# A change to a kernel

A Trainium2 kernel in raw Bass. Each change is traced through the code before it is run; then its result is given, and at the end why.

## The inputs

The reference program's inputs, by name, type and shape:

~~~text
x: float32 [3125, 128]
src: int32 [103125]
dst: int32 [103125]
edge_attr_32: float32 [103125, 32]
edge_weight: float32 [103125]
L0_gnn_W: float32 [32, 128]
L0_gnn_b: float32 [32]
L0_gnn_att_src: float32 [4, 32]
L0_gnn_att_dst: float32 [4, 32]
L2_gnn_w_in: float32 [128, 64]
L2_gnn_b_in: float32 [64]
L2_gnn_w_f1: float32 [32, 64]
L2_gnn_b_f1: float32 [64]
L2_gnn_w_f2: float32 [64, 64]
L2_gnn_b_f2: float32 [64]
L2_gnn_w_o1: float32 [64, 128]
L2_gnn_b_o1: float32 [128]
L2_gnn_w_o2: float32 [128, 128]
L2_gnn_b_o2: float32 [128]
L3_gnn_WQ: float32 [128, 128]
L3_gnn_bQ: float32 [128]
L3_gnn_WK: float32 [128, 128]
L3_gnn_bK: float32 [128]
L3_gnn_WV: float32 [128, 128]
L3_gnn_bV: float32 [128]
L3_gnn_WO: float32 [128, 128]
L3_gnn_bO: float32 [128]
L3_gnn_W1: float32 [128, 128]
L3_gnn_b1: float32 [128]
L3_gnn_W2: float32 [128, 128]
L3_gnn_b2: float32 [128]
L3_gnn_ln1_g: float32 [128]
L3_gnn_ln1_b: float32 [128]
L3_gnn_ln2_g: float32 [128]
L3_gnn_ln2_b: float32 [128]
~~~

## The kernel

This version passes the check below. Parts that the changes do not touch are left out, as marked.

~~~python
from contextlib import ExitStack
import math
import concourse.bass as bass
from concourse import mybir
F32 = mybir.dt.float32
BF16 = mybir.dt.bfloat16
F16 = mybir.dt.float16
I16 = mybir.dt.int16
I32 = mybir.dt.int32
U32 = mybir.dt.uint32
ALU = mybir.AluOpType
ACT = mybir.ActivationFunctionType
RMAX = bass.bass_isa.ReduceOp.max
RADD = bass.bass_isa.ReduceOp.add
# ... lines 15 to 17 left out
P = 128
N = 3125
D = 128
E = 103125
NCH = 7
CH = 448
NP = NCH * CH
HALF = NP // 2
NB = 112
NBLK = NP // NB
# ... lines 28 to 30 left out
G = 13
BODY = 2 * G
# ... lines 33 to 36 left out
R = 32
F2 = 64
NH = 8
HD = D // NH
SUB = 4
SUBS = [(k, min(SUB, G - k)) for k in range(0, G, SUB)]
NSUB = len(SUBS)
BODY_SUBS = [(b, s, k0, kn) for b in range(2) for s, (k0, kn) in enumerate(SUBS)]
def sub_at(i, n):
    return i + n // len(BODY_SUBS), BODY_SUBS[n % len(BODY_SUBS)]
ROWM = F2 + 1
GE = G * P
EPS = 1e-5
LOG2 = float(math.log(2.0))
# ... lines 51 to 56 left out
STEPS = [
# ... lines 58 to 61 left out
def ln_steps(n):
    return [f"{n}_mean", f"{n}_center", f"{n}_square", f"{n}_var", f"{n}_std", f"{n}_recip", f"{n}_out"]
def table_steps(n):
    return [f"{n}_{s}{q}" for q in range(NBLK // NCH) for s in ("mm", "cp")]
STEPS += ln_steps("ln0") + ["whT_mm", "whT_cp"] + table_steps("ta") + table_steps("tw")
STEPS += ["passA", "cnt_cp", "logit_pad", "logit_leaky", "logit_max", "logit_all", "logit_neg", "logit_exp",
# ... lines 68 to 74 stand in the diff
STEPS += ln_steps("ln4") + ["g1", "w1_mm", "w1_relu", "w2_mm", "w2_add"] + ln_steps("ln5") + ["g2", "x4"]
STEPS += [f"fin_{s}{q}" for q in range(NBLK // NCH) for s in ("mm", "cp")]
AT = {name: n + 1 for n, name in enumerate(STEPS)}
def build(nc, t, out):
    ctx = ExitStack()
    with ctx:
        def sb(name, shape, dt):
            return ctx.enter_context(nc.sbuf_tensor(name, shape, dt))
        def sem(name):
            return ctx.enter_context(nc.semaphore(name))
# ... lines 85 to 87 left out
        tab_2 = nc.dram_tensor("tab_2", (NP, F2), F32).ap()
# ... lines 89 to 92 left out
        acc = ctx.enter_context(nc.psum_tensor("acc", [P, NCH, 512], F32))
# ... lines 94 to 97 left out
        hT = sb("hT", [P, NP], F32)
        va = sb("va", [P, NP], F32)
        vb = sb("vb", [P, NP], F32)
# ... lines 101 to 112 left out
        gb = sb("gb", [P, 2, G, D], F32)
# ... lines 114 to 126 left out
        lk = gb[:, :, :, :].rearrange("p a k f -> p (a k f)")[:, 0:TILES * H0]
# ... lines 128 to 140 left out
        idx_a = sb("idx_a", [P, 2, G], I32)
        idx_b = sb("idx_b", [P, 2, G], I32)
        onehot = sb("onehot", [P, 2, NP], BF16)
        alpha = sb("alpha", [P, G * H0], F32)
# ... lines 145 to 152 stand in the diff
        place_f = ed[:, TILES:2 * TILES]
        halves = ed[:, 2 * TILES:4 * TILES].bitcast(F16)
        blk_of, rank, mask, sums = (halves[:, n * TILES:(n + 1) * TILES] for n in range(4))
        mask_off = ed[:, 3 * TILES:4 * TILES]
        blk_at = cnt[:, 2 * G * ROWM + P:]
        counts, offs, total, first_of = (blk_at[:, n * NBLK:(n + 1) * NBLK] for n in range(4))
# ... lines 159 to 162 left out
        more = blk_at[:, 4 * NBLK + 7 * NG:]
# ... lines 164 to 175 left out
        ohT = va[:, 0:G * P]
        ohT_m = [hT[:, n * SUB * P:(n + 1) * SUB * P] for n in range(4)]
        WB = G // 2 + 1
        def win_rows(b, c0, width):
            return gb[:, b, 0, c0:c0 + width]
        def win_rows_q(b):
            return va[:, G * P + b * D:G * P + (b + 1) * D]
# ... lines 183 to 189 left out
        def turned_m(n):
            return acc[:, 6, :].bitcast(BF16)[:, n * SUB * P:(n + 1) * SUB * P]
        iota_i = vb[:, :].bitcast(I32)
        iota_h = sb("iota_h", [P, NP], F16)
        ident = sb("ident", [P, P], F32)
# ... lines 195 to 197 left out
        ones_row = sb("ones_row", [1, P], F32)
# ... lines 199 to 204 left out
        zrec = sb("zrec", [P, NH], F32)
        zhm = sb("zhm", [P, NH], F32)
        w0 = sb("w0", [O0, D], F32)
        w0T = sb("w0T", [D, O0], F32)
# ... lines 209 to 216 stand in the diff
        SQ = ["WQ", "WK", "WV", "WO", "W1", "W2"]
        rows = sb("rows", [1, O0 + 2 * F2 + 3 * D], F32)
        ROW = {}
        at = 0
        for name, width in (("L0_gnn_b", O0), ("L2_gnn_b_in", F2), ("L2_gnn_b_f2", F2),
                            ("L3_gnn_bQ", D), ("L3_gnn_bK", D), ("L3_gnn_bV", D)):
            ROW[name] = rows[0:1, at:at + width]
            at += width
        COLS = ["L0_gnn_b", "L2_gnn_b_f1", "L2_gnn_b_o1", "L2_gnn_b_o2", "L3_gnn_bO", "L3_gnn_b1", "L3_gnn_b2",
                "L3_gnn_ln1_g", "L3_gnn_ln1_b", "L3_gnn_ln2_g", "L3_gnn_ln2_b"]
        cols = sb("cols", [P, len(COLS)], F32)
        def col(name):
            n = COLS.index(name)
            k = t[name].shape[0]
            return cols[0:k, n:n + 1]
        node_step = sem("node_step")
# ... lines 233 to 250 left out
        flt_T = sem("flt_T")
        flt_Tc = sem("flt_Tc")
        flt_h = sem("flt_h")
        flt_abs = sem("flt_abs")
        flt_exp = sem("flt_exp")
        flt_ln = sem("flt_ln")
        flt_hid = sem("flt_hid")
        flt_W = sem("flt_W")
# ... lines 259 to 264 stand in the diff
        rows_sent = [sem("rows_sent0"), sem("rows_sent1")]
        SENT = 16 * G * ITERS
        def heads(ap):
            return ap.rearrange("p (t h) -> p t h", h=H0)
        e4h, lkh = heads(e4), heads(lk)
        def e4h_at(tile):
            return heads(ed[:, bass.ds(tile * H0, G * H0)])
# ... lines 272 to 279 left out
        def msg_narrow(b):
            return srows[:, b, :, 0:F2]
        def res_of(m):
            f = m.shape[2]
# ... lines 284 to 286 left out
        def parts_narrow(b):
            both = parts[:, b, 0, :].rearrange("p (k f) -> p k f", f=D)
            return [both[:, :, 0:F2], both[:, :, F2:D], parts[:, b, 1, 0:G * F2].rearrange("p (k f) -> p k f", f=F2)]
        class Pass:
            def __init__(self, q, gathers=True, parts=True, local=False, scores=0, scatters=True, loads=False):
# ... lines 292 to 295 left out
                if gathers or loads:
# ... lines 297 to 321 left out
        pE = Pass("E", gathers=False, loads=True)
# ... lines 323 to 325 left out
        FULL = N // NB
        REST = N - FULL * NB
        LASTQ = NBLK // NCH - 1
        def begin(eng, name):
            if AT[name] > 1:
                eng.wait_ge(node_step, AT[name] - 1)
        def dram_tab(table):
            return table.rearrange("(b p) f -> p b f", p=NB)
        xv = t["x"]
        loads = [(tabs[:, 0:FULL, :], xv[0:FULL * NB, :].rearrange("(b p) f -> p b f", p=NB)),
# ... lines 336 to 348 stand in the diff
            sp.wait_ge(pads_set, 2)
            for dst_ap, src_ap in loads:
                sp.dma_start(dst_ap, src_ap).then_inc(loaded, 16)
            whole = (IB - 1) * P
            last = TILES - 1 - whole
            for name, staged, after, pads in (("dst", stage_i, None, 2), ("src", stage_i, "dst_f", 3),
                                              ("edge_weight", stage_f, "src_copy", 4)):
                if after:
                    sp.wait_ge(node_step, AT[after])
# ... lines 358 to 369 left out
            def store(table, width, stage, c0=0):
                sp.wait_ge(node_step, AT[stage])
                sp.dma_start(dram_tab(table)[:, :, c0:c0 + width], tabs[:, :, 0:width]).then_inc(tab_done, 16)
            def window_bases(i):
                _, bases = nc.values_load_multi_w_load_instructions(
                    grp_row[0:1, bass.ds(i * 2, 2)], engines=[SP_ENGINE], min_val=0, max_val=NP - P,
                    skip_runtime_bounds_check_because="groups() keeps the windows among the nodes")
                return bases
            def window_load(q, i, b, bases, table, c0, width, rows):
                sp.wait_ge(q.rows_used, i * 2 + (b + 1))
                sp.dma_start(rows, table[bass.ds(bases[b], P), c0:c0 + width])\
# ... lines 381 to 387 left out
            sp.wait_ge(cov_ready, 1)
            sp.wait_ge(tab_done, 16)
            with sp.If(sp.value_load(covered[0:1, 0:1], min_val=0, max_val=1)):
                window_rows(pA, tab_a, H0, H0, lambda b: win_rows(b, 0, H0))
# ... lines 392 to 408 stand in the diff
                    if local:
                        window_load(pM, i, b, bases, tab_2, 0, F2, win_rows(b, F2, F2))
                bases = window_bases(0) if local else None
                for b in range(2):
# ... lines 413 to 430 left out
            begin(sp, "passE")
            for b in range(2):
                sp.wait_ge(rows_sent[b], SENT)
            with sp.Fori(0, ITERS) as i:
                for b in range(2):
                    sp.wait_ge(pE.taken, i * 2 + (b + 1))
                    sp.dma_start(srows[:, b, :, :].rearrange("p k f -> p (k f)"),
                                 tab_m[bass.ds(i * (BODY * P) + b * GE, GE), :].rearrange("(p k) f -> p (k f)", k=G))\
# ... lines 439 to 445 left out
            sp.wait_ge(node_step, AT[f"fin_cp{LASTQ}"])
# ... lines 447 to 451 left out
        def _(pool):
# ... lines 453 to 457 left out
            link(nc.gpsimd.memset(ident[:, :], 0.0))
            link(nc.gpsimd.affine_select(out=ident[:, :], in_=ident[:, :], compare_op=ALU.not_equal, fill=1.0,
# ... lines 460 to 465 left out
            nc.gpsimd.iota(iota_i, pattern=[[1, NP]], base=-HALF, channel_multiplier=0).then_inc(node_step, 1)
            def gather(q, tables):
                pool.sem_inc(q.taken, 2)
                with pool.Fori(0, ITERS) as i:
                    for b in range(2):
                        pool.wait_ge(q.taken, i * 2 + (b + 1))
                        pool.nop(nofuse=True)
                        for table, idx, staged, buf, width in tables:
                            nc.gpsimd.tensor_copy(staged[:, b, :], idx[:, bass.ds(i * BODY + b * G, G)])\
# ... lines 475 to 477 left out
                        for k in range(G):
                            for table, idx, staged, buf, width in tables:
                                nc.gpsimd.indirect_dma_start(
                                    buf[:, b, k, 0:width], None, table[:, :],
                                    bass.IndirectOffsetOnAxis(ap=staged[:, b, k:k + 1].bitcast(U32), axis=0))\
                                    .then_inc(q.gathered[b], 16)
            begin(pool, "win_flag")
            nc.gpsimd.partition_all_reduce(colred[:, 1:2], colred[:, 0:1], P, RMAX).then_inc(node_step, 1)
            begin(pool, "grp_all")
            nc.gpsimd.partition_all_reduce(grp_ends_all, grp_ends, P, RMAX).then_inc(node_step, 1)
            by_src, by_dst = (src_idx, idx_a), (dst_idx, idx_b)
            pool.wait_ge(tab_done, 16)
            pool.wait_ge(node_step, AT["keys"])
# ... lines 491 to 493 left out
            with pool.Else():
                gather(pA, [(tab_a, *by_src, ga, 2 * H0), (tab_a, *by_dst, gb, 2 * H0)])
            begin(pool, "logit_all")
            nc.gpsimd.partition_all_reduce(colred[:, 1:2], colred[:, 0:1], P, RMAX).then_inc(node_step, 1)
# ... lines 498 to 502 left out
            begin(pool, "before")
            link(nc.gpsimd.memset(before, 1.0))
            nc.gpsimd.affine_select(out=before, in_=before, compare_op=ALU.is_ge, fill=0.0, base=-1,
                                    pattern=[[1, P]], channel_multiplier=-1).then_inc(node_step, 1)
# ... lines 507 to 518 left out
            def send(i, b, staged):
                pool.wait_ge(flt_m, i * len(BODY_SUBS) + (b * NSUB + 1))
                pool.nop(nofuse=True)
                nc.gpsimd.tensor_copy(place_g[:, b, :], place_i[:, bass.ds(i * BODY + b * G, G)])\
# ... lines 523 to 525 left out
                for s, (k0, kn) in enumerate(SUBS):
# ... lines 527 to 529 left out
                    for k in range(k0, k0 + kn):
                        nc.gpsimd.indirect_dma_start(
                            tab_m[:, :], bass.IndirectOffsetOnAxis(ap=place_g[:, b, k:k + 1].bitcast(U32), axis=0),
                            mrows[:, b, k, :], None).then_inc(rows_sent[b], 16)
            begin(pool, "filters")
# ... lines 535 to 549 left out
            begin(pool, "passE")
# ... lines 551 to 554 left out
            with pool.Else():
                gather(pF, [(tab_kv, *by_src, ga, 2 * D), (tab_q, *by_dst, gb, D)])
            begin(pool, "z_all")
            nc.gpsimd.partition_all_reduce(zall[:, :], zsum[:, :], P, RADD).then_inc(node_step, 1)
        @block.scalar
        def _(act):
            def stage(name, *args, **kw):
                begin(act, name)
                nc.scalar.activation(*args, **kw).then_inc(node_step, 1)
            def layernorm(n):
                stage(f"{n}_square", vb[:, :], va[:, :], ACT.Square)
                stage(f"{n}_std", nodes(vb[:, :]), acc[:, :, 0:CH], ACT.Sqrt, bias=eps_col[:, 0:1])
            def table(n, width, done):
                for r in range(LASTQ + 1):
# ... lines 569 to 571 left out
                    nc.scalar.activation(tabs[:, r * NCH:(r + 1) * NCH, 0:width], acc[0:NB, :, 0:width], ACT.Copy)\
                        .then_inc(node_step, 1)
            def turn_copy(q, i, b, s):
                k0, k1 = (0, WB) if s == 0 else (WB, G)
                act.wait_ge(q.turned, i * 4 + (b * 2 + s + 1))
                act.wait_ge(q.rows_used, i * 2 + (b + 2))
                nc.scalar.activation(ohT[:, k0 * P:k1 * P], small_bf()[:, 0:(k1 - k0) * P], ACT.Copy)\
                    .then_inc(q.turned_sb, 1)
            def split(q, i, b, source, widths):
                g1 = i * 2 + (b + 1)
                first, second = widths(b)[0:2]
                act.wait_ge(q.msg, g1)
                act.wait_ge(q.oh_used, i * BODY + (b * G + CREDIT - G))
                nc.scalar.activation(first, source(b), ACT.Copy).then_inc(q.part1, 1)
                act.wait_ge(q.rest1, g1)
                nc.scalar.activation(second, res_of(source(b)), ACT.Copy).then_inc(q.part2, 1)
            layernorm("ln0")
            stage("whT_cp", nodes(va[0:O0, :]), acc[0:O0, :, 0:CH], ACT.Identity, bias=col("L0_gnn_b"))
# ... lines 590 to 598 left out
            stage("cnt_cp", nodes(cnt[:, :]), acc[:, :, 0:CH], ACT.Copy)
            stage("logit_exp", e4, e4, ACT.Exp, bias=colred[:, 2:3])
            stage("exp_b1", exp_parts[:, :, 0:H0], e4h, ACT.Copy)
            stage("exp_b2", exp_parts[:, :, H0:2 * H0], lkh, ACT.Copy)
# ... lines 603 to 609 left out
            with act.Fori(0, ITERS) as i:
                for b in range(2):
                    act.wait_ge(pD.gathered[b], pD.have_rows(i))
                    act.wait_ge(pD.oh_used, i * BODY + (b * G + CREDIT - G))
                    nc.scalar.activation(parts_wide(b)[0], ga[:, b, :, 0:D], ACT.Copy).then_inc(pD.part1, 1)
                    act.wait_ge(pD.rest1, i * 2 + (b + 1))
                    nc.scalar.activation(parts_wide(b)[1], res_of(msg_wide(b)), ACT.Copy).then_inc(pD.part2, 1)
            layernorm("ln2")
            table("t2", F2, 3)
# ... lines 619 to 636 stand in the diff
                    nc.scalar.activation(e, e, ACT.Ln, bias=1.0).then_inc(flt_ln, 1)
                    if not last or n + 2 < len(BODY_SUBS):
                        attr_copy(i, n + 2, local)
            def all_filters(local):
# ... lines 641 to 643 left out
                with act.Fori(0, ITERS - 1) as i:
                    filters(i, False, local)
                filters(ITERS - 1, True, local)
# ... lines 647 to 650 left out
            begin(act, "passE")
            with act.Fori(0, ITERS) as i:
                for b in range(2):
                    act.wait_ge(pE.gathered[b], (i + 1) * 16)
                    act.wait_ge(pE.oh_used, i * BODY + (b * G + CREDIT - G))
                    nc.scalar.activation(parts_narrow(b)[0], msg_narrow(b), ACT.Copy).then_inc(pE.part1, 1)
                    act.wait_ge(pE.rest1, i * 2 + (b + 1))
                    nc.scalar.activation(parts_narrow(b)[1], res_of(msg_narrow(b)), ACT.Copy).then_inc(pE.part2, 1)
            stage("agg_cp", nodes(va[:, :]), acc[:, :, 0:CH], ACT.Copy)
            b_o1 = col("L2_gnn_b_o1")
            stage("o1_relu", nodes(va[:, :]), acc[:, :, 0:CH], ACT.Relu, bias=b_o1)
            stage("o1_abs", nodes(vb[:, :]), acc[:, :, 0:CH], ACT.Abs, bias=b_o1)
            stage("o1_exp", vb[:, :], vb[:, :], ACT.Exp, scale=-1.0)
            stage("o1_ln", vb[:, :], vb[:, :], ACT.Ln, bias=1.0)
# ... lines 665 to 669 left out
            def local_copies(i, b, first, end):
                for n, (b_, k0, k) in enumerate(BODY_LOCALS):
                    if b * NLB + first <= n < b * NLB + end:
                        act.wait_ge(pF.local, i * len(BODY_LOCALS) + (n + 1))
                        nc.scalar.activation(gb[:, b, k0:k0 + k, :], local_q(k).rearrange("p (k f) -> p k f", f=D),
                                             ACT.Copy).then_inc(local_sb, 1)
            def edges_F(i, last, local):
                for b in range(2):
# ... lines 678 to 683 left out
                    first, second, _ = parts_wide(b)
                    act.wait_ge(pF.msg, g1)
                    act.wait_ge(pF.oh_used, i * BODY + (b * G + CREDIT - G))
                    nc.scalar.activation(first, msg_wide(b), ACT.Copy).then_inc(pF.part1, 1)
# ... lines 688 to 691 left out
                    nc.scalar.activation(second, res_of(msg_wide(b)), ACT.Copy).then_inc(pF.part2, 1)
# ... lines 693 to 707 left out
            stage("w1_relu", nodes(va[:, :]), acc[:, :, 0:CH], ACT.Relu, bias=col("L3_gnn_b1"))
# ... lines 709 to 711 left out
        def _(dve):
            def step(ins):
                ins.then_inc(node_step, 1)
            def split(q, i, b, source, widths, between=None):
                g1 = i * 2 + (b + 1)
                first, second, third = widths(b)
                dve.wait_ge(q.part1, g1)
                nc.vector.tensor_tensor(res_of(source(b)), source(b), first, ALU.subtract).then_inc(q.rest1, 1)
# ... lines 720 to 727 left out
            def onehot_tile(q, i, n, key):
                dve.wait_ge(q.oh_used, i * BODY + (n - 1 + CREDIT))
                nc.vector.tensor_scalar(onehot[:, n % 2, :], iota_h[:, :], key[:, bass.ds(i * BODY + n, 1)], None,
# ... lines 731 to 760 left out
            def windows():
# ... lines 762 to 766 left out
                first, last, ca, cb, lim, base_a, base_b, off = (wtmp[:, j, :] for j in range(8))
# ... lines 768 to 800 left out
            def groups():
# ... lines 802 to 824 left out
                dve.sem_inc(node_step, 1)
            def onehots_grp(before, i, b, slot):
                g1 = i * 2 + (b + 1 + before)
                nc.vector.tensor_scalar(grp_key[:, :], dst_key[:, bass.ds(i * BODY + b * G, G)],
                                        grp_base[:, bass.ds(i * 2 + b, 1)], None, ALU.subtract).then_inc(grp_keyed, 1)
# ... lines 830 to 849 left out
            for name, array, pads, n_in in (("dst", dstf, 0.0, 1), ("src", srcf, 0.0, 2), ("w", ew[:, :], None, 3)):
# ... lines 851 to 854 left out
                else:
                    step(nc.vector.tensor_copy(stage_f[:, :, :], stage_i[:, :, :]))
                    if name == "dst":
                        dve.wait_ge(node_step, AT["dst_f"])
# ... lines 859 to 900 left out
            def edges_A_all():
                with dve.Fori(0, ITERS) as i:
                    for b in range(2):
                        dve.wait_ge(pA.gathered[b], pA.have_rows(i, 2))
                        dve.nop(nofuse=True)
                        nc.vector.tensor_tensor(e4h_at(i * BODY + b * G), ga[:, b, :, 0:H0], gb[:, b, :, H0:2 * H0],
# ... lines 907 to 926 left out
            with dve.Fori(0, ITERS) as i:
                for b in range(2):
                    g1 = i * 2 + (b + 1)
                    first = i * BODY + b * G
                    dve.wait_ge(pB.oh_used, i * 2 + (b + 1))
                    dve.nop(nofuse=True)
                    nc.vector.tensor_tensor(onehot_of_blk, iota_w[:, 0:NBLK].unsqueeze(1).broadcast_to([P, G, NBLK]),
                                            src_blk[:, bass.ds(first, G)].unsqueeze(2).broadcast_to([P, G, NBLK]),
                                            ALU.is_equal).then_inc(pB.part3, 1)
                    nc.vector.tensor_tensor(onehot_low(b), iota_h[:, 0:NB].unsqueeze(1).broadcast_to([P, G, NB]),
                                            src_low[:, bass.ds(first, G)].unsqueeze(2).broadcast_to([P, G, NB]),
# ... lines 938 to 940 left out
                    nc.vector.tensor_tensor(
                        exp_by_block(b), onehot_of_blk.unsqueeze(3).broadcast_to([P, G, NBLK, 3 * H0]),
                        exp_parts[:, bass.ds(first, G), :].unsqueeze(2).broadcast_to([P, G, NBLK, 3 * H0]),
                        ALU.mult).then_inc(pB.oh_ready, 1)
                    dve.wait_ge(pB.oh_ready, g1)
            den_parts = acc[0:NB, 0, 0:NBLK * 3 * H0].rearrange("p (j s h) -> p j s h", s=3, h=H0)
# ... lines 947 to 978 left out
            step(nc.vector.tensor_tensor(nodes(xT[:, :]), nodes(xT[:, :]), acc[:, :, 0:CH], ALU.add))
            layernorm("ln1", xT[:, :], True)
            begin(dve, "passD")
            def edges_D(targets):
                with dve.Fori(0, ITERS) as i:
                    for b in range(2):
                        g1 = i * 2 + (b + 1)
                        first, second, third = parts_wide(b)
                        dve.wait_ge(pD.part1, g1)
                        nc.vector.tensor_tensor(res_of(msg_wide(b)), ga[:, b, :, 0:D], first, ALU.subtract)\
# ... lines 989 to 997 left out
            begin(dve, "mean_recip")
            step(nc.vector.reciprocal(cnt[:, :], cnt[:, :]))
            begin(dve, "mean_mul")
            step(nc.vector.tensor_tensor(nodes(va[:, :]), nodes(cnt[:, :]), acc[:, :, 0:CH], ALU.mult))
# ... lines 1002 to 1007 stand in the diff
                ins.then_inc(place_step, 1)
                dve.wait_ge(place_step, placed[0])
            link(nc.vector.tensor_scalar(blk_of, src_idx[:, :], float(NB), None, ALU.is_ge))
            for j in range(2, NBLK):
# ... lines 1012 to 1015 left out
            for j in range(NBLK):
# ... lines 1017 to 1019 left out
                nc.vector.tensor_copy(counts[:, j:j + 1], sums[:, TILES - 1:TILES])
                link(nc.vector.tensor_tensor(rank, rank, mask, ALU.add))
            begin(dve, "counts")
            step(nc.vector.tensor_scalar(place_f, rank, -1.0, None, ALU.add))
            begin(dve, "places")
# ... lines 1025 to 1043 left out
            for w, blk in enumerate((blk_a, blk_b)):
# ... lines 1045 to 1057 left out
            begin(dve, "filters")
            def messages(i, first, last, local):
                for b in range(2):
                    if not first:
                        dve.wait_ge(rows_sent[b], i * (16 * G))
                        dve.nop(nofuse=True)
                    nc.vector.tensor_copy(mrows[:, b, :, F2], src_key[:, bass.ds(i * BODY + b * G, G)])
                    for s, (k0, kn) in enumerate(SUBS):
                        n1 = i * (2 * NSUB) + (b * NSUB + s + 1)
                        if local and s == 1 and not (last and b == 1):
# ... lines 1068 to 1075 stand in the diff
                        dve.nop(nofuse=True)
                        if local:
                            def by_tile(x):
                                return x.rearrange("p (k f) -> p k f", f=F2)
                            rows = mrows[:, b, k0:k0 + kn, 0:F2]
                            nc.vector.tensor_tensor(
                                rows, by_tile(small[:, s % 2 * SUB * F2:(s % 2 * SUB + kn) * F2]),
                                ew[:, bass.ds(i * BODY + (b * G + k0), kn)].unsqueeze(2).broadcast_to([P, kn, F2]),
                                ALU.mult).then_inc(flt_weighted, 1)
                            dve.wait_ge(flt_weighted, n1)
                            nc.vector.tensor_tensor(rows, rows, by_tile(acc[:, 4 + s % 2, 0:kn * F2]), ALU.mult)\
                                .then_inc(flt_m, 1)
                            continue
                        for j in range(kn):
                            k = k0 + j
                            ins = nc.vector.scalar_tensor_tensor(
                                out=mrows[:, b, k, 0:F2], in0=acc[:, 4 + s % 2, j * F2:(j + 1) * F2],
                                scalar=ew[:, bass.ds(i * BODY + (b * G + k), 1)], in1=ga[:, b, k, 0:F2],
# ... lines 1094 to 1110 left out
            dve.sem_inc(node_step, 1)
            begin(dve, "passE")
            def parts_E(i, b):
                g1 = i * 2 + (b + 1)
                first, second, third = parts_narrow(b)
                dve.wait_ge(pE.part1, g1)
                nc.vector.tensor_tensor(res_of(msg_narrow(b)), msg_narrow(b), first, ALU.subtract)\
# ... lines 1118 to 1121 left out
            def edges_E():
                with dve.Fori(0, ITERS) as i:
                    for b in range(2):
                        dve.wait_ge(pE.gathered[b], (i + 1) * 16)
                        for w, base in enumerate((base_sa, base_sb)):
                            ins = nc.vector.tensor_scalar(key_s[:, w, :], srows[:, b, :, F2],
                                                          base[:, bass.ds(i * 2 + b, 1)], None, ALU.subtract)
# ... lines 1129 to 1138 left out
            def edges_E_all():
                with dve.Fori(0, ITERS) as i:
                    for b in range(2):
                        dve.wait_ge(pE.gathered[b], (i + 1) * 16)
                        parts_E(i, b)
                        for k in range(G):
                            n = b * G + k
                            dve.wait_ge(pE.oh_used, i * BODY + (n - 1 + CREDIT))
                            ins = nc.vector.tensor_scalar(onehot[:, n % 2, :], iota_h[:, :], srows[:, b, k, F2:F2 + 1],
# ... lines 1148 to 1155 left out
            step(nc.vector.scalar_tensor_tensor(out=va[:, :], in0=va[:, :], scalar=-LOG2, in1=vb[:, :],
                                                op0=ALU.add, op1=ALU.add))
            begin(dve, "x3")
            step(nc.vector.scalar_tensor_tensor(out=nodes(xT[:, :]), in0=acc[:, :, 0:CH], scalar=col("L2_gnn_b_o2"),
# ... lines 1160 to 1162 left out
            def products(i, b, local):
# ... lines 1164 to 1166 left out
                nc.vector.tensor_tensor(msg[:, :].rearrange("p (k f) -> p k f", f=D), gb[:, b, :, :],
# ... lines 1168 to 1238 left out
        def _(pe):
            mm = nc.tensor.matmul
            acc_row = acc[:, :, :].rearrange("p c n -> p (c n)")
            def dense(name, w, x):
# ... lines 1243 to 1245 left out
                ins.then_inc(node_step, 1)
# ... lines 1247 to 1249 left out
            def table(n, x, w, bias=None):
                for r in range(LASTQ + 1):
# ... lines 1252 to 1261 left out
                    ins.then_inc(node_step, 1)
# ... lines 1263 to 1265 left out
            def close_acc(rows_out):
                for c in range(NCH):
                    ins = mm(acc[0:rows_out, c, 0:CH], zero_bf[:, 0:rows_out], zero_bf[:, :], start=False, stop=True)
                ins.then_inc(node_step, 1)
# ... lines 1270 to 1304 left out
            def turn(q, before, i, b):
                pe.wait_ge(grp_hot, i * 2 + (b + 1 + before))
# ... lines 1307 to 1333 left out
            def windows_F():
                def q_of_dst(i, b):
# ... lines 1336 to 1339 left out
                    for n, (b_, k0, kn) in enumerate(BODY_LOCALS):
# ... lines 1341 to 1343 left out
                        for k in range(k0, k0 + kn):
                            ins = mm(local_q(LB)[:, (k - k0) * D:(k - k0 + 1) * D], ohT[:, k * P:(k + 1) * P],
# ... lines 1346 to 1382 left out
            def narrow(b, k):
                return [parts[:, b, 0, k * D:(k + 1) * D], parts[:, b, 1, k * F2:(k + 1) * F2]]
            begin(pe, "x_T")
            pe.wait_ge(loaded, LOADED)
            for blk in range(NBLK):
                j = blk % BPC
                ins = nc.tensor.transpose(acc[:, blk // BPC, j * NB:(j + 1) * NB], tabs[:, blk, :], ident[0:NB, 0:NB])
            ins.then_inc(node_step, 1)
            for name, staged in (("dst_T", stage_f), ("ka_T", va), ("kb_T", vb), ("src_T", stage_f), ("w_T", stage_f)):
# ... lines 1392 to 1394 left out
                for j in range(IB):
                    ins = nc.tensor.transpose(acc[:, j, 0:P], staged[:, j, :], ident[:, :])
                ins.then_inc(node_step, 1)
            begin(pe, "wT_T")
            nc.tensor.transpose(small[0:O0, 0:2 * H0], att[:, :], ident[0:2 * H0, 0:2 * H0])
            nc.tensor.transpose(small[:, 64:64 + O0], w0[:, :], ident[0:O0, 0:O0]).then_inc(node_step, 1)
            layernorm("ln0", xT)
            dense("whT_mm", w0T[:, :], hT)
            table("ta", va[0:O0, :], attT[:, :])
            table("tw", hT, w0T[:, :], ROW["L0_gnn_b"])
            scatter("passA", counting, P, pA, pA, windows_A)
            begin(pe, "passB")
            den_acc = acc[0:NB, 0, 0:NBLK * 3 * H0]
            mm(den_acc, zero_bf[:, 0:NB], zero_bf[:, 0:NBLK * 3 * H0], start=True, stop=False)
            pe.sem_inc(pB.oh_used, 2)
            with pe.Fori(0, ITERS) as i:
                for b in range(2):
                    pe.wait_ge(pB.oh_ready, i * 2 + (b + 1))
                    for k in range(G):
                        ins = mm(den_acc, onehot_low(b)[:, k, :], exp_by_block(b)[:, k, :, :].rearrange("p j s -> p (j s)"),
                                 start=False, stop=False)
                    ins.then_inc(pB.oh_used, 1)
            mm(den_acc, zero_bf[:, 0:NB], zero_bf[:, 0:NBLK * 3 * H0], start=False, stop=True).then_inc(node_step, 1)
            scatter("passC", wide, P, pC, pC, lambda: in_windows(pC, wide))
            layernorm("ln1", xT)
            table("th", hT, None)
            scatter("passD", wide, P, pD, pD, lambda: in_windows(pD, wide))
            layernorm("ln2", xT)
            table("t2", hT, w_in[:, :], ROW["L2_gnn_b_in"])
            begin(pe, "counts_mm")
            mm(small[:, 0:NBLK], before, counts, start=True, stop=True)
            mm(small[:, P:P + NBLK], avg[:, :], counts, start=True, stop=True).then_inc(node_step, 1)
            def attr_T(i, n, local):
                i, (b, s, k0, kn) = sub_at(i, n)
                if s == 0:
                    pe.wait_ge(attr_in[b], (i + 1) * (16 * (b + 1)))
                    if local:
                        pe.wait_ge(grp_hot, i * 2 + (b + 1 + GRP_M))
                if local:
# ... lines 1434 to 1450 stand in the diff
                if local:
                    if s == 0:
                        pe.wait_ge(pM.rows_in[b], (i + 1) * 16)
                    for j in range(kn):
                        at = (n % 2 * SUB + j) * F2
                        ins = mm(small[:, at:at + F2], ohT_m[n % 4][:, j * P:(j + 1) * P], win_rows(b, F2, F2),
# ... lines 1457 to 1466 stand in the diff
                    if not last or n + 1 < len(BODY_SUBS):
                        attr_hidden(i, n + 1)
                    if not last or n + 2 < len(BODY_SUBS):
                        attr_T(i, n + 2, local)
                    attr_filter(i, n, local)
            begin(pe, "filters")
            def all_filters(local):
                attr_T(0, 0, local)
                attr_hidden(0, 0)
                attr_T(0, 1, local)
# ... lines 1477 to 1482 stand in the diff
            with pe.Else():
                all_filters(False)
            begin(pe, "passE")
            open_acc(P)
            pe.sem_inc(pE.oh_used, CREDIT)
            with pe.If(pe.value_load(covered_s[0:1, 0:1], min_val=0, max_val=1)):
                with pe.Fori(0, ITERS) as i:
                    _, offs = nc.values_load_multi_w_load_instructions(
                        blk_offs[0:1, bass.ds(i * 4, 4)], engines=[PE_ENGINE], min_val=0, max_val=NCH * BPSUM - NB,
                        skip_runtime_bounds_check_because="blocks of nodes by their number")
                    for b in range(2):
                        pe.wait_ge(pE.oh_ready, i * 2 + (b + 1))
                        pe.wait_ge(pE.part3, i * 2 + (b + 1))
                        for k in range(G):
                            for st in narrow(b, k):
                                for w in range(2):
                                    ins = mm(acc_row[0:st.shape[1], bass.ds(offs[2 * b + w], NB)], st,
# ... lines 1500 to 1504 left out
            dense("o1_mm", w_o1[:, :], va)
            dense("o2_mm", w_o2[:, :], va)
            layernorm("ln3", xT)
            for n, name in ((0, "tq"), (1, "tk"), (2, "tv")):
                table(name, hT, wsq[:, n, :], ROW["L3_gnn_b" + "QKV"[n]])
            scatter("passF", wide, P, pF, pF, windows_F)
            dense("wo_mm", wsq[:, 3, :], va)
            layernorm("ln4", hT)
            dense("w1_mm", wsq[:, 4, :], hT)
            dense("w2_mm", wsq[:, 5, :], va)
            layernorm("ln5", hT)
            table("fin", xT, None)
_INS = ['x', 'src', 'dst', 'edge_attr_32', 'edge_weight', 'L0_gnn_W', 'L0_gnn_b', 'L0_gnn_att_src', 'L0_gnn_att_dst',
 'L2_gnn_w_in', 'L2_gnn_b_in', 'L2_gnn_w_f1', 'L2_gnn_b_f1', 'L2_gnn_w_f2', 'L2_gnn_b_f2', 'L2_gnn_w_o1',
# ... lines 1519 to 1521 left out
def kernel(**inputs):
# ... lines 1523 to 1528 left out
    for name in _INS:
        a = _np.ascontiguousarray(inputs[name])
        arrays[f"in_{name}_dram"] = a
        args[name] = nc.dram_tensor(f"in_{name}_dram", a.shape, _mybir.dt.from_np(a.dtype), kind="ExternalInput").ap()
# ... lines 1533 to 1536 left out
~~~

## The check

Each version is built for the chip and then run in the instruction-level simulator with its race detector on. The run must end, and the outputs must be finite and agree with the reference within bounds. A version can fail by a data race, a semaphore race, a deadlock, NaN or inf, wrong values, a read of memory that it has not written, or a refusal by the build. The simulator fills memory that was never written with NaN and refuses most reads of bytes that still belong to an earlier tile.

## Change 1, to the kernel above

~~~diff
--- before.py
+++ after.py
@@ -68,7 +68,7 @@
           "exp_b1", "exp_r1", "exp_b2", "exp_b3"]
 STEPS += ["passB", "den_1", "den_2", "den_3", "den_recip", "passC", "x1"]
 STEPS += ln_steps("ln1") + table_steps("th") + ["passD", "mean_max", "mean_recip", "mean_mul", "x2"]
-STEPS += ln_steps("ln2") + table_steps("t2") + ["before", "counts", "counts_mm", "places", "filters", "passE", "agg_cp", "o1_mm"]
+STEPS += ln_steps("ln2") + table_steps("t2") + ["before", "pair_zero", "counts", "counts_mm", "places", "filters", "passE", "agg_cp", "o1_mm"]
 STEPS += ["o1_relu", "o1_abs", "o1_exp", "o1_ln", "o1_sum", "o2_mm", "x3"]
 STEPS += ln_steps("ln3") + table_steps("tq") + table_steps("tk") + table_steps("tv") + ["passF"]
 STEPS += ["z_sum", "z_all", "z_recip", "z_head", "z_red", "att_cp", "wo_mm", "wo_add"]
@@ -145,8 +145,11 @@
         ex = sb("ex", [P, G, NH], F32)
         exv = sb("exv", [P, G, NH], F32)
         zacc = sb("zacc", [P, G, NH], F32)
-        attrT, hid, hid_r, hid_e = ([v[0:rows_, n * SUB * P:(n + 1) * SUB * P] for v in (va, vb)]
-                                    for n, rows_ in enumerate((R, F2, F2, F2)))
+        attrT, hid, hid_r, hid_e = ([v[:, n * SUB * P:(n + 1) * SUB * P] for v in (va, vb)] for n in range(4))
+        attrs = gb[:, :, :, :].rearrange("p a k f -> p a (k f)")[:, :, SUB * D:SUB * D + G * R]
+        w_f1_pair, w_f2_pair, b_f2_sub = (hT[0:rows_, at_:at_ + w_] for rows_, at_, w_ in
+                                          ((P, 4 * SUB * P, 2 * F2), (P, 4 * SUB * P + P, 2 * F2),
+                                           (1, 4 * SUB * P + 2 * P, SUB * F2)))
         mrows = cnt[:, 0:2 * G * ROWM].rearrange("p (a k f) -> p a k f", a=2, f=ROWM)
         before = cnt[:, 2 * G * ROWM:2 * G * ROWM + P]
         place_i = ed[:, 0:TILES].bitcast(I32)
@@ -209,8 +212,6 @@
         att = sb("att", [2 * H0, O0], F32)
         attT = sb("attT", [O0, 2 * H0], F32)
         w_in = sb("w_in", [D, F2], F32)
-        w_f1 = sb("w_f1", [R, F2], F32)
-        w_f2 = sb("w_f2", [F2, F2], F32)
         w_o1 = sb("w_o1", [2 * F2, D], F32)
         w_o2 = sb("w_o2", [D, D], F32)
         wsq = sb("wsq", [D, 6, D], F32)
@@ -259,6 +260,7 @@
         flt_m = sem("flt_m")
         flt_weighted = sem("flt_weighted")
         place_step = sem("place_step")
+        pair_loaded = sem("pair_loaded")
         block_step = sem("block_step")
         keys_made = sem("keys_made")
         rows_made = sem("rows_made")
@@ -336,13 +338,22 @@
                  (tabs[0:REST, FULL, :], xv[FULL * NB:N, :]),
                  (w0[:, :], t["L0_gnn_W"]), (att[0:H0, :], t["L0_gnn_att_src"]),
                  (att[H0:2 * H0, :], t["L0_gnn_att_dst"]), (w_in[:, :], t["L2_gnn_w_in"]),
-                 (w_f1[:, :], t["L2_gnn_w_f1"]), (w_f2[:, :], t["L2_gnn_w_f2"]),
                  (w_o1[0:F2, :], t["L2_gnn_w_o1"]), (w_o1[F2:2 * F2, :], t["L2_gnn_w_o1"]),
                  (w_o2[:, :], t["L2_gnn_w_o2"])]
         loads += [(wsq[:, n, :], t["L3_gnn_" + name]) for n, name in enumerate(SQ)]
         loads += [(ap, t[name].rearrange("(o f) -> o f", o=1)) for name, ap in ROW.items()]
         loads += [(col(name), t[name].rearrange("(f o) -> f o", o=1)) for name in COLS]
+        b_f1 = cols[:, COLS.index("L2_gnn_b_f1"):COLS.index("L2_gnn_b_f1") + 1]
+        loads += [(b_f1[F2:2 * F2, :], t["L2_gnn_b_f1"].rearrange("(f o) -> f o", o=1))]
         LOADED = 16 * len(loads)
+        pair_loads = [(w_f1_pair[k * R:(k + 1) * R, k % 2 * F2:(k % 2 + 1) * F2], t["L2_gnn_w_f1"]) for k in range(SUB)]
+        pair_loads += [(w_f2_pair[k * F2:(k + 1) * F2, k * F2:(k + 1) * F2], t["L2_gnn_w_f2"]) for k in range(2)]
+        pair_loads += [(b_f2_sub[:, k * F2:(k + 1) * F2], t["L2_gnn_b_f2"].rearrange("(o f) -> o f", o=1))
+                       for k in range(SUB)]
+        def pairs(kn):
+            return [(j, min(2, kn - j)) for j in range(0, kn, 2)]
+        def hidden_of(v, kn):
+            return v[0:min(kn, 2) * F2, 0:len(pairs(kn)) * P]
         WIN_OFFS = 24
         @block.sync
         def _(sp):
@@ -392,17 +403,22 @@
             store(tab_w, O0 + H0, "den_recip")
             store(tab_h, D, f"th_cp{LASTQ}")
             store(tab_2, F2, f"t2_cp{LASTQ}")
+            sp.wait_ge(node_step, AT["pair_zero"])
+            for dst_ap, src_ap in pair_loads:
+                sp.dma_start(dst_ap, src_ap).then_inc(pair_loaded, 16)
             begin(sp, "filters")
             av = t["edge_attr_32"]
+            def attr_tiles(b):
+                return attrs[:, b, :].rearrange("p (k f) -> p k f", f=R)
             def attributes(b, first, edges):
                 if b == 0:
-                    sp.dma_start(gb[:, b, :, 0:R], av[bass.ds(first, G * P), :].rearrange("(k e) f -> e k f", e=P))\
+                    sp.dma_start(attr_tiles(b)[:, :, :], av[bass.ds(first, G * P), :].rearrange("(k e) f -> e k f", e=P))\
                         .then_inc(attr_in[b], 16)
                 else:
-                    sp.dma_start(gb[:, b, 0:G - 1, 0:R],
+                    sp.dma_start(attr_tiles(b)[:, 0:G - 1, :],
                                  av[bass.ds(first, (G - 1) * P), :].rearrange("(k e) f -> e k f", e=P))\
                         .then_inc(attr_in[b], 16)
-                    sp.dma_start(gb[0:edges, b, G - 1, 0:R], av[bass.ds(first + (G - 1) * P, edges), :])\
+                    sp.dma_start(attr_tiles(b)[0:edges, G - 1, :], av[bass.ds(first + (G - 1) * P, edges), :])\
                         .then_inc(attr_in[b], 16)
             def all_attributes(local):
                 def rows(i, b, bases):
@@ -619,18 +635,21 @@
             begin(act, "filters")
             def attr_copy(i, n, local):
                 k = sub_at(i, n)[1][3]
+                attr_rows = k * R
                 act.wait_ge(flt_T, i * len(BODY_SUBS) + (n + 1))
                 if local:
                     nc.scalar.activation(ohT_m[n % 4][:, 0:k * P], turned_m(n % 2)[:, 0:k * P], ACT.Copy)
-                nc.scalar.activation(attrT[n % 2][:, 0:k * P], acc[0:R, n % 2, 0:k * P], ACT.Copy).then_inc(flt_Tc, 1)
+                nc.scalar.activation(attrT[n % 2][0:attr_rows, 0:P], acc[0:attr_rows, n % 2, 0:P], ACT.Copy)\
+                    .then_inc(flt_Tc, 1)
             def filters(i, last, local):
                 for n, (b, s, k0, k) in enumerate(BODY_SUBS):
                     n1 = i * len(BODY_SUBS) + (n + 1)
-                    relu, e = hid_r[n % 2][:, 0:k * P], hid_e[n % 2][:, 0:k * P]
+                    relu, e = hidden_of(hid_r[n % 2], k), hidden_of(hid_e[n % 2], k)
                     act.wait_ge(flt_h, n1)
-                    hidden = acc[0:F2, 2 + n % 2, 0:k * P]
-                    nc.scalar.activation(e, hidden, ACT.Abs, bias=col("L2_gnn_b_f1")).then_inc(flt_abs, 1)
-                    nc.scalar.activation(relu, hidden, ACT.Relu, bias=col("L2_gnn_b_f1"))
+                    hidden = hidden_of(acc[:, 2 + n % 2, :], k)
+                    bias = b_f1[0:hidden.shape[0], :]
+                    nc.scalar.activation(e, hidden, ACT.Abs, bias=bias).then_inc(flt_abs, 1)
+                    nc.scalar.activation(relu, hidden, ACT.Relu, bias=bias)
                     act.wait_ge(flt_abs, n1)
                     nc.scalar.activation(e, e, ACT.Exp, scale=-1.0).then_inc(flt_exp, 1)
                     act.wait_ge(flt_exp, n1)
@@ -1002,6 +1021,9 @@
             begin(dve, "x2")
             step(nc.vector.tensor_tensor(xT[:, :], xT[:, :], va[:, :], ALU.add))
             layernorm("ln2", xT[:, :], True)
+            begin(dve, "pair_zero")
+            nc.vector.memset(w_f1_pair, 0.0)
+            step(nc.vector.memset(w_f2_pair, 0.0))
             placed = [0]
             def link(ins):
                 placed[0] += 1
@@ -1068,8 +1090,8 @@
                             onehots_grp(GRP_M, i + b, 1 - b, 1 - b)
                         dve.wait_ge(flt_ln, n1)
                         nc.vector.scalar_tensor_tensor(
-                            out=hid[s % 2][:, 0:kn * P], in0=hid_r[s % 2][:, 0:kn * P], scalar=-LOG2,
-                            in1=hid_e[s % 2][:, 0:kn * P], op0=ALU.add, op1=ALU.add).then_inc(flt_hid, 1)
+                            out=hidden_of(hid[s % 2], kn), in0=hidden_of(hid_r[s % 2], kn), scalar=-LOG2,
+                            in1=hidden_of(hid_e[s % 2], kn), op0=ALU.add, op1=ALU.add).then_inc(flt_hid, 1)
                         if s == 0 and not local:
                             dve.wait_ge(pM.gathered[b], pM.have_rows(i))
                         dve.wait_ge(flt_W, n1)
@@ -1434,17 +1456,19 @@
                     for j in range(kn):
                         nc.tensor.transpose(turned_m(n % 2)[:, j * P:(j + 1) * P], onehot_grp(b)[:, k0 + j, :],
                                             ident_bf[:, :])
-                for j in range(kn):
-                    ins = nc.tensor.transpose(acc[0:R, n % 2, j * P:(j + 1) * P], gb[:, b, k0 + j, 0:R], ident[:, :])
-                ins.then_inc(flt_T, 1)
+                nc.tensor.transpose(acc[0:kn * R, n % 2, 0:P], attrs[:, b, k0 * R:(k0 + kn) * R], ident[:, :])\
+                    .then_inc(flt_T, 1)
             def attr_hidden(i, n):
                 n1 = i * len(BODY_SUBS) + (n + 1)
                 i, (b, s, k0, kn) = sub_at(i, n)
                 pe.wait_ge(flt_Tc, n1)
                 if s == NSUB - 1:
                     pe.sem_inc(attr_used, 1)
-                mm(acc[0:F2, 2 + n % 2, 0:kn * P], w_f1[:, :], attrT[n % 2][:, 0:kn * P], start=True, stop=True)\
-                    .then_inc(flt_h, 1)
+                for j, c in pairs(kn):
+                    at = slice(j * R, (j + c) * R)
+                    ins = mm(acc[0:c * F2, 2 + n % 2, j // 2 * P:(j // 2 + 1) * P], w_f1_pair[at, 0:c * F2],
+                             attrT[n % 2][at, 0:P], start=True, stop=True)
+                ins.then_inc(flt_h, 1)
             def attr_filter(i, n, local):
                 b, s, k0, kn = BODY_SUBS[n]
                 pe.wait_ge(flt_hid, i * len(BODY_SUBS) + (n + 1))
@@ -1457,10 +1481,10 @@
                                  start=True, stop=True)
                     if s == NSUB - 1:
                         ins.then_inc(pM.rows_used, 1)
-                for j in range(kn):
-                    o = acc[:, 4 + n % 2, j * F2:(j + 1) * F2]
-                    mm(o, ones_row[0:1, :], ROW["L2_gnn_b_f2"], start=True, stop=False)
-                    ins = mm(o, hid[n % 2][:, j * P:(j + 1) * P], w_f2[:, :], start=False, stop=True)
+                mm(acc[:, 4 + n % 2, 0:kn * F2], ones_row[0:1, :], b_f2_sub[:, 0:kn * F2], start=True, stop=False)
+                for j, c in pairs(kn):
+                    ins = mm(acc[:, 4 + n % 2, j * F2:(j + c) * F2], hid[n % 2][0:c * F2, j // 2 * P:(j // 2 + 1) * P],
+                             w_f2_pair[0:c * F2, 0:c * F2], start=False, stop=True)
                 ins.then_inc(flt_W, 1)
             def filters(i, last, local):
                 for n in range(len(BODY_SUBS)):
@@ -1477,6 +1501,7 @@
                 with pe.Fori(0, ITERS - 1) as i:
                     filters(i, False, local)
                 filters(ITERS - 1, True, local)
+            pe.wait_ge(pair_loaded, 16 * len(pair_loads))
             pe.sem_inc(pM.rows_used, 2)
             with pe.If(pe.value_load(covered[0:1, 0:1], min_val=0, max_val=1)):
                 all_filters(True)
~~~

### Trace

1. Hunks, in order.
 - STEPS gains "pair_zero" between "before" and "counts".
 - attrT/hid/hid_r/hid_e take all 128 partitions of va and vb. attrs is columns 512..927 of each gb half. w_f1_pair is hT columns 2048..2175, w_f2_pair 2176..2303, b_f2_sub row 0 of 2304..2559.
 - Tiles w_f1 and w_f2 go; semaphore pair_loaded is added.
 - loads loses two entries and gains one (b_f1 copy at partitions 64..127); pair_loads and helpers pairs, hidden_of are added.
 - SP issues pair_loads after "pair_zero"; attributes land in attrs.
 - ACT copies [kn*R, P] and works on hidden_of shapes.
 - DVE zeroes both pair matrices; its softplus sum uses hidden_of.
 - PE: one transpose per sub-block (banks 0, 1), paired hidden matmuls (banks 2, 3), one bias matmul plus paired output matmuls (banks 4, 5), and a wait on pair_loaded.

2. Does the new step break the node_step count? AT is rebuilt from STEPS. Pool increments "before" once, then `begin(dve, "pair_zero")` waits for exactly that, and `step(nc.vector.memset(w_f2_pair, 0.0))` makes the one increment. `begin(dve, "counts")` waits for the value DVE itself has just produced. Pool's "before" needs t2_cp, made by PE and ACT after ln2, which DVE has already finished issuing. No cycle. The rank links start later than they did, harmlessly.

3. The first memset carries no increment. Vector's queue is FIFO, so the second memset's increment covers the first. SP's `sp.wait_ge(node_step, AT["pair_zero"])` precedes the DMAs into those bytes.

4. Is hT still being read at that moment? The last readers are the matmuls of table("t2", hT, ...); they precede t2_cp and hence "before". During filters ohT_m covers hT columns 0..4*512-1 = 0..2047, ending where w_f1_pair starts. b_f2_sub ends at 2560 of 3136. The next printed use of hT is ln3, after pass E. Lines 1025 to 1057 are partly left out and give no printed use of hT.

5. pair_loads: 4 + 2 + 4 = 10 DMAs on one semaphore, waited for as 16*10 = 160. Ten increments of 16 give 160 only when all have landed, so the shared counter is unambiguous. PE waits before `pe.sem_inc(pM.rows_used, 2)`, ahead of both branches. SP's issue comes before `begin(sp, "filters")` and depends on nothing PE does in filters.

6. loads: LOADED is computed after the added entry, so the new count is used. b_f1 is cols column 1; col() fills partitions 0..63, the new entry 64..127. ACT reads `b_f1[0:hidden.shape[0], :]`, 128 or 64 rows, all written.

7. attrs against other gb users. `win_rows(b, F2, F2)` is columns 64..127 of the half; attrs is 512..927 of 1664. Disjoint. The non-local gather reaches ga. Where onehot_grp lives is left out. Old attributes sat at stride 128 across the whole half.

8. Tail of attributes: 103125 edges over bodies of 3328 gives a last body starting at 99840; half 1 starts at 101504 and has 1621 edges, 12 whole tiles and 85 rows. Rows 85..127 of tile 12 keep the previous trip's finite data at the same address. Does stale data spread? After the transpose an edge is a column, so each stays separate.

9. Transpose: SUBS are (0,4), (4,4), (8,4), (12,1). For kn=4 the input is [128,128], output partitions j*32..j*32+31 hold tile j. For kn=1 the output is [32,128]. ACT copies acc[0:kn*32, n%2, 0:128] to attrT, matching.

10. Hidden matmuls, kn=4: pairs gives (0,2), (2,2). First: rows 0..63 of w_f1_pair, columns 0..127. Block k=0 sits at rows 0..31, columns 0..63; k=1 at rows 32..63, columns 64..127; the rest is zero. Output partitions 0..63 are tile 0, 64..127 tile 1, columns 0..127. Second: rows 64..127, same pattern, columns 128..255. For kn=1: rows 0..31, columns 0..63, output [64,128]. Start partitions 0 and 64 are legal row positions and both operands agree. Two start=True groups in one bank: the second clears bits only, and neither accumulates, so values stand.

11. Can those two matmuls collide? They use row tiles 0 and 64 and write bank 2+n%2 with nothing between them. The Trainium skill's PSUM page says different row tiles may not access one PSUM bank at the same time and that a collision is reported on hardware. Columns are disjoint, but the page counts bank and quadrant. The TensorE page says matmuls start and finish in program order, yet also that row tiles overlap. Both writes are on one engine's queue; whether the race detector models overlap of two row tiles of one engine is not something the Trainium skill says. This stays open as a genuine risk on the chip.

12. ACT and DVE: hidden_of gives [128,256] for kn=4 and [64,128] for kn=1 on accumulator, relu, e and hid alike. All start at partition 0. Column areas are 512 wide and disjoint: 0, 512, 1024, 1536. DVE uses s%2, equal to n%2 since NSUB=4 is even.

13. Output matmuls: the bias matmul with start=True writes columns 0..kn*64-1, setting their bits. Then hid[0:128, 0:128] against the block-diagonal w_f2_pair adds to columns 0..127, giving tile 0 in 0..63 and tile 1 in 64..127; the second pair targets 128..255. Each has start=False, so bits stay set. For kn=1, 64 rows and 64 columns. `hid[...][.., j//2*P ...]` agrees with step 10. The zero blocks meet only finite values.

14. Reuse. attr_T(n+2) overwrites bank n%2 after attr_hidden(n) waited for flt_Tc(n). attr_copy(n+2) overwrites attrT[n%2] after ACT waited for flt_h(n), carried by the last matmul of the pair. attr_hidden(n+2) comes after attr_filter(n), whose flt_hid wait follows Ln, which follows both reads of the bank. In trip 0, a middle trip and the last, flt_T, flt_h and flt_W each get one increment per sub-block, as previously. attr_used is incremented after flt_Tc of s=3, so refilled gb rows have all been transposed.

15. Weighing. Values, counts and orders close. The riskiest new read is w_f1_pair and its siblings in hT, closed by `pe.wait_ge(pair_loaded, 16 * len(pair_loads))`. The place left open is the pair of row tiles into a single bank, which would show as a PSUM bank conflict if the detector counts same-engine overlap. The expectation is a pass, with that conflict as the main alternative.

Verdict before the run: it passes the check (chance of passing: 76 in 100).

### Result

The version failed with a data race.

~~~text
PsumBankConflict: PSUM bank conflict (core 0): PE WRITE(acc) and the earlier PE WRITE(acc) both use PSUM bank 2, partitions 0-31, and nothing orders them: the earlier instruction is PE instruction #14036 and engine PE is only synchronized with PE instructions through #14035. PSUM collision: two Tensor Engine matmuls from different row tiles (stationary operands at SBUF partitions 0 and 64, tiling mode 64x128) write the same PSUM bank quadrant (partitions 0-127 and 0-127) without ordering. The PE array runs different row tiles of one tiling mode concurrently; on trn2 this is NRT error 1004 (PSUM_COLLISION) at 4 or more fp32 columns per matmul and silently wrong sums at 1-2 columns.
Prior Instruction I-9892 :  PE Matmult wait:S[flt_Tc]>=1 out=[dt.float32@acc_set+1024:[[3584, 128], [1, 128]]] in=[dt.float32@va_set:[[3136, 64], [1, 128]], dt.float32@hT_set+2048:[[3136, 64], [1, 128]]] start_tensor_calc=True stop_tensor_calc=True tile_size=(64, 128) tile_position=(0, 0) 
Current Instruction I-9893 :  PE Matmult out=[dt.float32@acc_set+1152:[[3584, 128], [1, 128]]] in=[dt.float32@va_set+200704:[[3136, 64], [1, 128]], dt.float32@hT_set+202752:[[3136, 64], [1, 128]]] start_tensor_calc=True stop_tensor_calc=True tile_size=(64, 128) tile_position=(64, 0)  update:S[flt_h]++1
~~~

## Why change 1 failed

Another version passed the same check. Against the failing version (the hunks that bear on the fault; one other is left out):

~~~diff
--- before.py
+++ after.py
@@ -147,9 +147,9 @@
         zacc = sb("zacc", [P, G, NH], F32)
         attrT, hid, hid_r, hid_e = ([v[:, n * SUB * P:(n + 1) * SUB * P] for v in (va, vb)] for n in range(4))
         attrs = gb[:, :, :, :].rearrange("p a k f -> p a (k f)")[:, :, SUB * D:SUB * D + G * R]
-        w_f1_pair, w_f2_pair, b_f2_sub = (hT[0:rows_, at_:at_ + w_] for rows_, at_, w_ in
-                                          ((P, 4 * SUB * P, 2 * F2), (P, 4 * SUB * P + P, 2 * F2),
-                                           (1, 4 * SUB * P + 2 * P, SUB * F2)))
+        w_f1_pairs, w_f2_pair, b_f2_sub = (hT[0:rows_, at_:at_ + w_] for rows_, at_, w_ in
+                                           ((P, 4 * SUB * P, SUB * F2), (P, 4 * SUB * P + SUB * F2, 2 * F2),
+                                            (1, 4 * SUB * P + (SUB + 2) * F2, SUB * F2)))
         mrows = cnt[:, 0:2 * G * ROWM].rearrange("p (a k f) -> p a k f", a=2, f=ROWM)
         before = cnt[:, 2 * G * ROWM:2 * G * ROWM + P]
         place_i = ed[:, 0:TILES].bitcast(I32)
@@ -346,7 +346,7 @@
         b_f1 = cols[:, COLS.index("L2_gnn_b_f1"):COLS.index("L2_gnn_b_f1") + 1]
         loads += [(b_f1[F2:2 * F2, :], t["L2_gnn_b_f1"].rearrange("(f o) -> f o", o=1))]
         LOADED = 16 * len(loads)
-        pair_loads = [(w_f1_pair[k * R:(k + 1) * R, k % 2 * F2:(k % 2 + 1) * F2], t["L2_gnn_w_f1"]) for k in range(SUB)]
+        pair_loads = [(w_f1_pairs[k * R:(k + 1) * R, k * F2:(k + 1) * F2], t["L2_gnn_w_f1"]) for k in range(SUB)]
         pair_loads += [(w_f2_pair[k * F2:(k + 1) * F2, k * F2:(k + 1) * F2], t["L2_gnn_w_f2"]) for k in range(2)]
         pair_loads += [(b_f2_sub[:, k * F2:(k + 1) * F2], t["L2_gnn_b_f2"].rearrange("(o f) -> o f", o=1))
                        for k in range(SUB)]
@@ -1022,7 +1022,7 @@
             step(nc.vector.tensor_tensor(xT[:, :], xT[:, :], va[:, :], ALU.add))
             layernorm("ln2", xT[:, :], True)
             begin(dve, "pair_zero")
-            nc.vector.memset(w_f1_pair, 0.0)
+            nc.vector.memset(w_f1_pairs, 0.0)
             step(nc.vector.memset(w_f2_pair, 0.0))
             placed = [0]
             def link(ins):
@@ -1465,9 +1465,9 @@
                 if s == NSUB - 1:
                     pe.sem_inc(attr_used, 1)
                 for j, c in pairs(kn):
-                    at = slice(j * R, (j + c) * R)
-                    ins = mm(acc[0:c * F2, 2 + n % 2, j // 2 * P:(j // 2 + 1) * P], w_f1_pair[at, 0:c * F2],
-                             attrT[n % 2][at, 0:P], start=True, stop=True)
+                    ins = mm(acc[0:c * F2, 2 + n % 2, j // 2 * P:(j // 2 + 1) * P],
+                             w_f1_pairs[0:kn * R, j * F2:(j + c) * F2], attrT[n % 2][0:kn * R, 0:P],
+                             start=True, stop=True)
                 ins.then_inc(flt_h, 1)
             def attr_filter(i, n, local):
                 b, s, k0, kn = BODY_SUBS[n]
~~~

For a sub-block of four tiles, `pairs(kn)` gives (0, 2) and (2, 2), so `at = slice(j * R, (j + c) * R)` is rows 0..63, then 64..127. The stationary operand `w_f1_pair[at, 0:c * F2]` therefore starts at partition 0 in I-9892 and at 64 in I-9893: two row tiles of mode 64x128. Both write bank `2 + n % 2`, bank 2 here, over partitions 0-127, in adjacent columns (offsets 1024 and 1152), with nothing between them.

The rule is on the PSUM page and in the message: different row tiles may not write one bank and quadrant at the same time, and software must order them. Disjoint columns do not help, since the bank is one RAM.

The repair widens the weights to `w_f1_pairs`, with block k at columns k*64, and both matmuls contract over `0:kn * R` (128 or 32 rows, start 0). One row tile remains, so the overlap itself is cured; the zero blocks remove the other pair's terms.

The chip would raise the error too: the PSUM page reports error 1004 as measured at 4 or more fp32 columns per matmul, and these have 128.

The trace in hindsight. Step 11 found the pair and the rule, then left it open: "whether the race detector models overlap of two row tiles of one engine is not something the Trainium skill says." The check as given runs a race detector and fails a version by a data race, and the page's rule is explicit for two TensorE writes. In-order start and finish of matmuls was set against it, although the TensorE page shows row tiles running concurrently. Step 15 then put a pass first, despite a conflict certain at the first `attr_hidden(0, 0)`.

Step 10 called the start partitions legal and closed on "values stand"; legal positions 0 and 64 are exactly what makes two row tiles. In step 13 both output matmuls start at partition 0, so they are one row tile. The lone row-0 bias matmul has another contraction size, and the printed run stopped before it.

In step 1 the bank lists were right; step 7's "Old attributes sat at stride 128" was an idle remark.

To carry over. When a change slices the contraction rows of matmuls, compare the start partitions of the stationary operands of neighbouring matmuls: different row tiles of one tiling mode writing one PSUM bank and quadrant need ordering, even on one engine and in disjoint columns.
